# A change to a kernel

A Trainium2 kernel in raw Bass. Each change is traced through the code before it is run; then its result is given, and at the end why.

## The inputs

From the reference program:

~~~python
kernel_name = 'mk_adj_ffn_d1_adj_r2_c8e84a'
_drawn_inputs = setup_inputs
def setup_inputs(seed: int=0):
    np.random.seed(seed)
    _w = jnp.asarray
    def _rec_inputs():
        import jax
        import jax.numpy as jnp
        _gk = jax.random.key(seed)
        x = -0.0002928 + 1 * jax.random.normal(jax.random.fold_in(_gk, 1), (32, 256, 128), jnp.float32)
        _w = (1.0 + jnp.arange(256, dtype=jnp.float32)) ** (-0.5)
        _w = _w / _w.mean()
        _pij = jnp.clip(0.015625 * _w[:, None] * _w[None, :], 0.0, 1.0)
        _a = jax.random.uniform(jax.random.fold_in(_gk, 2), (32, 256, 256)) < _pij
        adj = _a.astype(jnp.int32)
        return (x, adj)
    x, adj = _rec_inputs()
    def _L0_gnn_setup():
        import jax, jax.numpy as jnp
        import numpy as np
        B, N, DIN, DOUT = (16, 512, 128, 128)
        NEG_SLOPE = 0.2
        key = jax.random.key(seed)
        k1, k2, k3, k4 = jax.random.split(key, 4)
        h = jax.random.normal(k1, (B, N, DIN), dtype=jnp.float32)
        adj_mask = jax.random.randint(k2, (B, N, N), 0, 2, dtype=jnp.int32)
        W = jax.random.normal(k3, (DOUT, DIN), dtype=jnp.float32) * (1.0 / np.sqrt(DIN))
        a = jax.random.normal(k4, (2 * DOUT,), dtype=jnp.float32) * (1.0 / np.sqrt(2 * DOUT))
        return {'h': h, 'adj_mask': adj_mask, 'W': W, 'a': a}
    _L0_gnn_all = _L0_gnn_setup()
    _L0_gnn_in = {k: v for k, v in _L0_gnn_all.items() if k in ('W', 'a')}
    del _L0_gnn_all
    def _L0_ffn_setup():
        import jax, jax.numpy as jnp
        import numpy as np
        TOP_K = 2
        LN_EPS = 1e-05
        key = jax.random.key(seed)
        ks = jax.random.split(key, 8)
        B, S, D, E, H = (16, 512, 128, 8, 512)
        x = jax.random.normal(ks[0], (B, S, D), dtype=jnp.float32)
        Wr = jax.random.normal(ks[1], (D, E), dtype=jnp.float32) * 0.1
        br = jnp.zeros((E,), dtype=jnp.float32)
        ln_g = jnp.ones((E, D), dtype=jnp.float32)
        ln_b = jnp.zeros((E, D), dtype=jnp.float32)
        W1 = jax.random.normal(ks[2], (E, D, H), dtype=jnp.float32) * (1.0 / np.sqrt(D))
        b1 = jnp.zeros((E, H), dtype=jnp.float32)
        W2 = jax.random.normal(ks[3], (E, H, D), dtype=jnp.float32) * (1.0 / np.sqrt(H))
        b2 = jnp.zeros((E, D), dtype=jnp.float32)
        return {'x': x, 'Wr': Wr, 'br': br, 'ln_g': ln_g, 'ln_b': ln_b, 'W1': W1, 'b1': b1, 'W2': W2, 'b2': b2}
    _L0_ffn_all = _L0_ffn_setup()
    _L0_ffn_in = {k: v for k, v in _L0_ffn_all.items() if k in ('Wr', 'br', 'ln_g', 'ln_b', 'W1', 'b1', 'W2', 'b2')}
    del _L0_ffn_all
    return {'x': x, 'adj': adj, 'L0_gnn_W': _L0_gnn_in['W'], 'L0_gnn_a': _L0_gnn_in['a'], 'L0_ffn_Wr': _L0_ffn_in['Wr'], 'L0_ffn_br': _L0_ffn_in['br'], 'L0_ffn_ln_g': _L0_ffn_in['ln_g'], 'L0_ffn_ln_b': _L0_ffn_in['ln_b'], 'L0_ffn_W1': _L0_ffn_in['W1'], 'L0_ffn_b1': _L0_ffn_in['b1'], 'L0_ffn_W2': _L0_ffn_in['W2'], 'L0_ffn_b2': _L0_ffn_in['b2']}
def setup_inputs(seed=0):
    import zlib
    import numpy as np
    out = dict(_drawn_inputs(seed))
    spreads = {'L0_ffn_br': (0.0, 0.1),
     'L0_ffn_ln_g': (1.0, 0.2),
     'L0_ffn_ln_b': (0.0, 0.1),
     'L0_ffn_b1': (0.0, 0.1),
     'L0_ffn_b2': (0.0, 0.1)}
    factors = {}
    for name, (base, spread) in spreads.items():
        noise = np.random.default_rng([zlib.crc32(name.encode()), seed]).standard_normal(out[name].shape)
        drawn = base * np.exp(spread * noise) if base else spread * noise
        out[name] = jnp.asarray(drawn.astype(out[name].dtype))
    for name, factor in factors.items():
        out[name] = (out[name] * factor).astype(out[name].dtype)
    return out
~~~

## The kernel

This version passes the check below. Parts that the changes do not touch are left out, as marked.

~~~python
from contextlib import ExitStack
import concourse.bass as bass
from concourse import mybir
F32 = mybir.dt.float32
BF16 = mybir.dt.bfloat16
I32 = mybir.dt.int32
U32 = mybir.dt.uint32
ALU = mybir.AluOpType
ACT = mybir.ActivationFunctionType
AX_X = mybir.AxisListType.X
P = 128
EPS = 1e-5
SLOPE = 0.2
MASKED = -1e36
FLOOR = -1e31
TINY = 1e-30
TOPK = 2
class Chain:
    def __init__(self, engine, s, name, n, per_pass):
        self.engine, self.sem, self.name, self.base, self.per_pass, self.k = engine, s[name], name, n * per_pass, per_pass, 0
    def mark(self, ins):
        self.k += 1
        ins.then_inc(self.sem, 1)
    def wait(self):
        self.engine.wait_ge(self.sem, self.base + self.k)
    def waits(self):
        return self.name, self.base + self.k
    def step(self, ins):
        self.mark(ins)
        yield
        self.wait()
    def close(self):
        assert self.k == self.per_pass, (self.k, self.per_pass)
def weave(*stages):
    stages = [g for g in stages if g is not None]
    while stages:
        for g in list(stages):
            if next(g, stages) is stages:
                stages.remove(g)
class Step:
    def __init__(self, n, slots):
        self.n, self.i, self.u, self.known = n, n // slots, n % slots, True
    @staticmethod
    def of_loop(i, u, slots):
        st = Step(0, slots)
        st.i, st.u, st.known = i + u // slots, u % slots, False
        st.n = slots * i + u
        return st
    def late(self, k):
        return bool(not self.known or self.n >= k)
def gat_moe(nc, x, adj, gat_w, gat_a, wr, br, ln_g, ln_b, w1, b1, w2, b2, out):
    B, N, D = x.shape
    E, _, H = w1.shape
    assert D == P and N == 2 * P and E == 8 and H % P == 0
    HC = H // P
    GS = 2
    TS = GS * N // P
    STEPS = B // GS
    TOK = B * N
    NT = TOK // P
    W = N
    PEELED = 4
    SLOTS2 = 4
    SLOTS3 = 4
    CONSTS = 14
    assert STEPS % 2 == 0 and STEPS > PEELED
    SLOTS = 256
    SC = SLOTS // P
    PB = 512 // SLOTS
    TILES = TOK * TOPK // SLOTS + E
    REGION = TOK + SLOTS
    SPARE = E * REGION
    SPARE_ROWS = E * SLOTS
    ROW = D + 4
    DEST, WGT = D, D + 1
    assert TILES % SLOTS2 == 0
    NP = HC + 3
    WCOLS = H + HC * D + NP
    G_COL = H + HC * D
    B_COL, B1_COL, B2_COL = G_COL + 1, G_COL + 2, G_COL + 2 + HC
    rows_dram = nc.dram_tensor("rows_by_expert", [SPARE + SPARE_ROWS, ROW], F32, kind="Internal").ap()
    y_dram = nc.dram_tensor("weighted_expert_rows", [TOK * TOPK, D], F32, kind="Internal").ap()
    x_t = x.rearrange("b (c p) d -> p (b c) d", p=P)
    adj_t = adj.rearrange("b (c p) j -> p (b c) j", p=P)
    out_t = out.rearrange("b (c p) d -> p (b c) d", p=P)
    y_t = y_dram.rearrange("(t p k) d -> p t (k d)", p=P, k=TOPK)
    with ExitStack() as ctx:
        def sb(name, shape, dt=F32):
            return ctx.enter_context(nc.sbuf_tensor(name, shape, dt))
        def sem(name):
            return ctx.enter_context(nc.semaphore(name))
        bank = [ctx.enter_context(nc.psum_tensor(f"bank{i}", [P, 512], F32)) for i in range(4)]
        pair = ctx.enter_context(nc.psum_tensor("pair", [P, 2, 512], F32))
        hid_a = ctx.enter_context(nc.psum_tensor("hid_a", [P, 2, 512], F32))
        ps_hnT, ps_ej, ps_O, ps_xtT = bank[0], bank[1], bank[2], bank[3]
        ps_Wh = pair[:, :, 0:2 * (D + 1)].rearrange("p b (t c) -> p b t c", c=D + 1)
        ps_PT = hid_a
        ps_logit = bank[3][:, 0:TS * E].rearrange("p (t e) -> p t e", e=E)
        ps_rank = hid_a[:, 1, 0:TS * E].rearrange("p (t e) -> p t e", e=E)
        ps_count = bank[0][:, 0:E]
# ... lines 101 to 103 left out
        ps_y = bank[2]
        ident = sb("ident", [P, P])
        before = sb("before", [P, P], BF16)
        ones_bf = sb("ones_bf", [P, P], BF16)
# ... lines 108 to 115 left out
        wa2_rep = sb("wa2_rep", [P, P])
        wr_sb = sb("wr_sb", [P, E])
        br_sb = sb("br_sb", [P, E])
        prow = sb("prow", [E, NP * P])
# ... lines 120 to 129 left out
        hnT = sb("hnT", [P, TS * P])
        Wh = sb("Wh", [P, 2, TS, D + 1])
        sc = sb("sc", [P, 2, TS, W])
        smax = sb("smax", [P, 2, TS])
# ... lines 134 to 141 left out
        PT = sb("PT", [P, GS, 2, W])
# ... lines 143 to 146 left out
        rstd2 = sb("rstd2", [P, 2, 2, TS])
        xt = sb("xt", [P, TS, D])
        xtT = sb("xtT", [P, TS * P])
        pay = sb("pay", [P, 2, TS, TOPK, ROW])
        logit = sb("logit", [P, 2, TS, E])
        top = sb("top", [P, 2, TOPK, TS])
        cand = sb("cand", [P, 2, TS, E])
        first = sb("first", [P, 2, TS])
        pick = sb("pick", [P, 2, TS, TOPK, E])
        both = sb("both", [P, 2, TS, E], BF16)
        both_sum = sb("both_sum", [P, E])
        seen = sb("seen", [P, E])
        seen_bf = sb("seen_bf", [P, 2, E], BF16)
        slot_of = sb("slot_of", [P, 2, TS, E])
        chosen = sb("chosen", [P, 2, TS, TOPK, E])
        pos = sb("pos", [P, 2, TS, TOPK], I32)
        dlt = sb("dlt", [P, 2, TS])
        ew = sb("ew", [P, 2, TS])
        wden = sb("wden", [P, 2, TS])
        dest = sb("dest", [P, TS, TOPK])
        cnt = sb("cnt", [1, E])
        cnt_up = sb("cnt_up", [1, E], I32)
# ... lines 169 to 190 left out
        s = {n: sem(n) for n in (
            "small_loaded", "wall_loaded", "spare_filled", "consts", "wT_ready", "wT_copied", "wa_ready", "wa_copied",
            "prow_T", "prow_copied", "pads_made",
            "x_loaded0", "x_loaded1", "adj_loaded0", "adj_loaded1",
            "mneg_made", "hn_made", "hnT_ready", "hnT_copied", "ej_ready", "wh_ready", "wh_copied",
            "scores_made", "bias_made", "exps_made", "p_made", "pT0_ready", "pT1_ready", "pT0_copied", "pT1_copied",
            "O_ready", "x1_made", "xt_made", "xn_made", "xn_copied", "xtT_ready", "xtT_copied", "logits_ready",
            "logits_read", "gap_made", "ew_made", "both_made", "rank_ready", "rank_read", "pos_made", "weights_made",
            "dest_made", "dest_next", "scattered0", "scattered1", "dve_a1", "dve_a2", "dve_b1", "dve_b2", "dve_c1", "dve_c2",
            "count_ready", "shift2_made", "res_out2", "res_out3", "ypair_in2", "ypair_in3", "dve_plan", "plan_made", "pads_written",
            "rows_in0", "rows_in1", "rows_in2", "rows_in3", "wexp_in0", "wexp_in1", "wexp_in2", "wexp_in3",
            "meta_made", "var1_made", "var2_made", "rstd1_made", "rstd2_made", "seen_final", "wa2_made", "xT_ready", "xeT_made", "hid_ready", "gelu_made",
            "yT_ready", "yT_made", "y_ready", "yw_made", "y_out0", "y_out1", "y_out2", "y_out3",
            "ypair_in0", "ypair_in1", "osum_made", "res_made", "res_out0", "res_out1")}
        count_regs = {}
        def wait_apart(engine, *waits):
            counts = []
            for j, (name, v) in enumerate(waits):
                if not isinstance(v, int):
                    key = (engine.engine, j)
                    if key not in count_regs:
                        count_regs[key] = engine.alloc_register(f"count{j}")
                    engine.reg_mov(count_regs[key], v)
                    v = engine.snap(count_regs[key])
                counts.append((name, v))
            engine.wait_ge(s["consts"], CONSTS)
            for name, v in counts:
                engine.wait_ge(s[name], v)
        def walk_part1(engine, run):
            for n in range(PEELED):
                run(*(Step(n - k, 2) if n >= k else None for k in range(4)))
            with engine.Fori(PEELED // 2, STEPS // 2) as i:
                for u in range(2):
                    run(*(Step.of_loop(i, u - k, 2) for k in range(4)))
            for n in range(STEPS, STEPS + 3):
                run(*(Step(n - k, 2) if n - k < STEPS else None for k in range(4)))
        def walk_part2(engine, run):
            for n in range(2 * SLOTS2):
                run(*(Step(n - k, SLOTS2) if n >= k else None for k in range(4)))
            with engine.Fori(2, TILES // SLOTS2) as i:
                for u in range(SLOTS2):
                    run(*(Step.of_loop(i, u - k, SLOTS2) for k in range(4)))
            for n in range(TILES, TILES + 3):
                run(*(Step(n - k, SLOTS2) if n - k < TILES else None for k in range(4)))
        block = ctx.enter_context(nc.Block())
        @block.sync
        def _(sp):
            sp.dma_start(gatw_sb[:, :], gat_w).then_inc(s["small_loaded"], 16)
            with nc.allow_non_contiguous_dma(reason="256 numbers"):
                sp.dma_start(gata_sb[:, :], gat_a.rearrange("(k p) -> p k", p=P)).then_inc(s["small_loaded"], 16)
            sp.dma_start(wr_sb[:, :], wr).then_inc(s["small_loaded"], 16)
            sp.dma_start(br_sb[:, :], br.partition_broadcast(P)).then_inc(s["small_loaded"], 16)
            sp.dma_start(prow[:, 0:P], ln_g).then_inc(s["small_loaded"], 16)
# ... lines 244 to 246 left out
            def load_step(st):
                if st.late(2):
                    sp.wait_ge(s["var1_made"], st.n - 1)
                sp.dma_start(xall[:, bass.ds(TS * st.n, TS), :], x_t[:, bass.ds(TS * st.n, TS), :])\
                  .then_inc(s[f"x_loaded{st.u}"], 16)
                if st.late(2):
                    sp.wait_ge(s["mneg_made"], st.n - 1)
                sp.dma_start(adj_sb[:, st.u], adj_t[:, bass.ds(TS * st.n, TS), :]).then_inc(s[f"adj_loaded{st.u}"], 16)
# ... lines 255 to 263 left out
            def store_pads(first_row, done):
                sp.dma_start(rows_dram[bass.ds(first_row, SLOTS), :].rearrange("(p c) r -> p c r", c=SC),
                             pad_rows[:, :, :]).then_inc(s[done], 16)
# ... lines 267 to 272 left out
            for u in range(2):
                sp.wait_ge(s[f"scattered{u}"], 16 * TS * TOPK * (STEPS // 2))
            sp.wait_ge(s["spare_filled"], 16 * E)
            sp.wait_ge(s["pads_written"], 16 * E)
# ... lines 277 to 297 left out
            def load_pair(st):
                if st.late(SLOTS3):
                    sp.wait_ge(s["res_made"], st.n - (SLOTS3 - 1))
                sp.dma_start(ypair[:, st.u], y_t[:, bass.ds(TS * st.n, TS), :]).then_inc(s[f"ypair_in{st.u}"], 16)
# ... lines 302 to 307 left out
        def _(pool):
            done = 0
            def built(ins):
                nonlocal done
                done += 1
                ins.then_inc(s["consts"], 1)
                pool.wait_ge(s["consts"], done)
            built(pool.memset(ident[:, :], 0.0))
            built(pool.affine_select(out=ident[:, :], in_=ident[:, :], compare_op=ALU.not_equal, fill=1.0,
                                     base=0, pattern=[[-1, P]], channel_multiplier=1))
            built(pool.memset(ones_bf[:, :], 1.0))
# ... lines 319 to 324 left out
            built(pool.tensor_copy(iota_t[:, :], count_i[0:1, 0:TILES]))
            built(pool.iota(count_i[:, 0:TS * TOPK], pattern=[[P * TOPK, TS], [1, TOPK]], base=0,
                            channel_multiplier=TOPK))
            built(pool.tensor_copy(dest[:, :, :], count_i[:, 0:TS * TOPK].rearrange("p (t k) -> p t k", k=TOPK)))
            built(pool.memset(seen[:, :], 0.0))
            built(pool.memset(nhalf[:, :, :], -0.5))
            built(pool.memset(pay[:, :, :, :, :], 0.0))
            assert done == CONSTS
            pool.memset(pad_rows[:, :, :], 0.0).then_inc(s["pads_made"], 1)
            pool.wait_ge(s["pads_made"], 1)
            pool.memset(pad_rows[:, :, DEST:DEST + 1].bitcast(I32), TOK * TOPK).then_inc(s["pads_made"], 1)
            def root1(st):
                wait_apart(pool, ("var1_made", st.n + 1))
                pool.tensor_tensor(rstd1[:, st.u], var1[:, st.u], nhalf[:, 0], ALU.pow).then_inc(s["rstd1_made"], 1)
            def root2(st):
                wait_apart(pool, ("var2_made", st.n + 1))
                pool.tensor_tensor(rstd2[:, st.u], var2[:, st.u], nhalf[:, :, :], ALU.pow)\
                    .then_inc(s["rstd2_made"], 1)
            def address(st):
                if st.late(2):
                    wait_apart(pool, (f"scattered{st.u}", 16 * TS * TOPK * st.i))
                pool.tensor_copy(pay[:, st.u, :, :, DEST].bitcast(I32), dest[:, :, :]).then_inc(s["dest_made"], 1)
                wait_apart(pool, ("dest_made", st.n + 1))
                pool.tensor_scalar(dest[:, :, :], dest[:, :, :], float(TS * P * TOPK), None, ALU.add)\
                    .then_inc(s["dest_next"], 1)
                wait_apart(pool, ("dest_next", st.n + 1), ("xn_copied", st.n + 1), ("xn_made", st.n + 1),
                           ("pos_made", st.n + 1), ("weights_made", st.n + 1))
            def send(st, tiles):
                for t in tiles:
                    for k in range(TOPK):
                        pool.indirect_dma_start(
                            out=rows_dram[:, :],
                            out_offset=bass.IndirectOffsetOnAxis(ap=pos[:, st.u, t, k:k + 1], axis=0),
                            in_=pay[:, st.u, t, k, :], in_offset=None).then_inc(s[f"scattered{st.u}"], 16)
            def run(a, b, c, d):
                if a:
                    root1(a)
                if d:
                    send(d, range(TS // 2, TS))
                if c:
                    address(c)
                    send(c, range(TS // 2))
                if b:
                    root2(b)
            walk_part1(pool, run)
            def send_y(r):
                wait_apart(pool, ("yw_made", r.n + 1))
                for c in range(SC):
                    pool.indirect_dma_start(
                        out=y_dram[:, :],
                        out_offset=bass.IndirectOffsetOnAxis(ap=goes_to[:, r.u, c:c + 1], axis=0),
                        in_=yw[:, r.u, c, :], in_offset=None,
                        bounds_check=TOK * TOPK - 1, oob_is_err=False).then_inc(s[f"y_out{r.u}"], 16)
            walk_part2(pool, lambda r0, r1, r2, r3: r3 and send_y(r3))
        @block.scalar
        def _(act):
            act.wait_ge(s["wT_ready"], 1)
            act.copy(wcat[:, 0:D], ps_hnT[:, 0:D]).then_inc(s["wT_copied"], 1)
            def exps(a, tiles):
                for t in tiles:
                    act.activation(ex_hi[:, a.u, t], sc[:, a.u, t], ACT.Exp, bias=bias_hi[:, a.u, t:t + 1])
                    last = act.activation(ex_lo[:, a.u, t], sc[:, a.u, t], ACT.Exp,
                                          bias=bias_lo[:, a.u, t:t + 1], scale=SLOPE)
                last.then_inc(s["exps_made"], 1)
            def normed(b, which, to):
                for t in range(TS):
                    last = act.activation(to[:, t], xall[:, bass.ds(TS * b.n + t, 1), :].rearrange("p a d -> p (a d)"),
                                          ACT.Identity, bias=shift2[:, b.u, which, t:t + 1],
                                          scale=rstd2[:, b.u, which, t:t + 1])
                return last
            def run(a, b, c, d):
                if b:
                    for g in range(GS):
                        act.wait_ge(s[f"pT{g}_ready"], b.n + 1)
                        if b.late(1):
                            act.wait_ge(s["O_ready"], b.n)
                        act.copy(PT[:, g].rearrange("p j i -> p (j i)"), ps_PT[:, g, :]).then_inc(s[f"pT{g}_copied"], 1)
                if c:
                    act.wait_ge(s["gap_made"], c.n + 1)
                    act.activation(ew[:, c.u], dlt[:, c.u], ACT.Exp).then_inc(s["ew_made"], 1)
                if a:
                    act.wait_ge(s["hnT_ready"], a.n + 1)
                    if a.late(1):
                        act.wait_ge(s["wh_ready"], a.n)
                    act.copy(hnT[:, :], ps_hnT[:, :]).then_inc(s["hnT_copied"], 1)
                    act.wait_ge(s["wh_ready"], a.n + 1)
                    if a.late(2):
                        act.wait_ge(s["O_ready"], a.n - 1)
                        act.wait_ge(s["bias_made"], a.n - 1)
                    act.copy(Wh[:, a.u].rearrange("p (b t) c -> p b (t c)", b=2),
                             pair[:, :, 0:2 * (D + 1)]).then_inc(s["wh_copied"], 1)
                    act.wait_ge(s["bias_made"], a.n + 1)
                    act.wait_ge(s["scores_made"], a.n + 1)
                    if a.late(2):
                        act.wait_ge(s["pT1_ready"], a.n - 1)
                        act.wait_ge(s["p_made"], GS * (a.n - 1))
                    exps(a, range(TS // 2))
                if b:
                    wait_apart(act, ("shift2_made", b.n + 1), ("rstd2_made", b.n + 1),
                               *[("xtT_ready", b.n)] * b.late(1))
                    normed(b, 0, xt).then_inc(s["xt_made"], 1)
                if a:
                    exps(a, range(TS // 2, TS))
                if b:
                    act.wait_ge(s["xtT_ready"], b.n + 1)
                    if b.late(1):
                        act.wait_ge(s["logits_ready"], b.n)
                    act.copy(xtT[:, :], ps_xtT[:, :]).then_inc(s["xtT_copied"], 1)
                    if b.late(2):
                        wait_apart(act, (f"scattered{b.u}", 16 * TS * TOPK * b.i))
                    normed(b, 1, pay[:, b.u, :, 0, 0:D]).then_inc(s["xn_made"], 1)
                    act.wait_ge(s["xn_made"], b.n + 1)
                    act.copy(pay[:, b.u, :, 1, 0:D], pay[:, b.u, :, 0, 0:D]).then_inc(s["xn_copied"], 1)
            walk_part1(act, run)
            def gelu(r):
                act.wait_ge(s[f"wexp_in{r.u}"], 16 * (r.i + 1))
                if r.late(2):
                    act.wait_ge(s["yT_ready"], r.n - 1)
                for c in range(HC):
                    if c % PB == 0:
                        act.wait_ge(s["hid_ready"], HC // PB * r.n + c // PB + 1)
                    act.activation(hidT[:, r.u % 2, c], ps_hid[r.u % 2][:, c // PB, bass.ts(c % PB, SLOTS)], ACT.Gelu,
                                   bias=wexp[:, r.u, B1_COL + c:B1_COL + c + 1]).then_inc(s["gelu_made"], 1)
            walk_part2(act, lambda r0, r1, r2, r3: r1 and gelu(r1))
            def store_out(st):
                act.wait_ge(s["res_made"], st.n + 1)
                act.dma_start(out_t[:, bass.ds(TS * st.n, TS), :], res[:, st.u]).then_inc(s[f"res_out{st.u}"], 16)
            for n in range(SLOTS3):
                store_out(Step(n, SLOTS3))
            with act.Fori(1, STEPS // SLOTS3) as i:
                for u in range(SLOTS3):
                    store_out(Step.of_loop(i, u, SLOTS3))
            for u in range(SLOTS3):
                act.wait_ge(s[f"res_out{u}"], 16 * (STEPS // SLOTS3))
        @block.tensor
        def _(pe):
            pe.wait_ge(s["consts"], CONSTS)
            pe.wait_ge(s["small_loaded"], 16 * 8)
            pe.transpose(ps_hnT[:, 0:D], gatw_sb[:, :], ident[:, :]).then_inc(s["wT_ready"], 1)
            pe.matmul(ps_ej[:, 0:2], gatw_sb[:, :], gata_sb[:, :], start=True, stop=True).then_inc(s["wa_ready"], 1)
            for c in range(NP):
                last = pe.transpose(ps_O[:, bass.ts(c, E)], prow[:, bass.ts(c, P)], ident[0:E, 0:E])
            last.then_inc(s["prow_T"], 1)
            pe.wait_ge(s["wT_copied"], 1)
            pe.wait_ge(s["wa_copied"], 1)
            pe.wait_ge(s["prow_copied"], 1)
            def rank(st):
                pe.wait_ge(s["both_made"], st.n + 1)
                pe.wait_ge(s["pT1_copied"], min(st.n + 2, STEPS) if st.known else st.n + 2)
                pe.matmul(ps_rank, before[:, :], both[:, st.u], start=True, stop=False)
                for t in range(TS - 1):
                    pe.matmul(ps_rank[:, t + 1:TS], ones_bf[:, :],
                              both[:, st.u, t].unsqueeze(1).to_broadcast([P, TS - 1 - t, E]), start=False, stop=False)
                pe.matmul(ps_rank, ones_bf[:, :], seen_bf[:, st.u].unsqueeze(1).to_broadcast([P, TS, E]),
                          start=False, stop=True).then_inc(s["rank_ready"], 1)
            def run(a, b, c, d):
                if b:
                    if b.late(2):
                        pe.wait_ge(s["rank_read"], b.n - 1)
                    for g in range(GS):
                        pe.wait_ge(s["p_made"], GS * b.n + g + 1)
                        if b.late(1):
                            pe.wait_ge(s[f"pT{g}_copied"], b.n)
                        for it in range(2):
                            for jc in range(2):
                                last = pe.transpose(ps_PT[:, g, jc * W + it * P:jc * W + (it + 1) * P],
                                                    ex_hi[:, b.u, 2 * g + it, bass.ts(jc, P)], ident[:, :])
                        last.then_inc(s[f"pT{g}_ready"], 1)
                if a:
                    pe.wait_ge(s["hn_made"], a.n + 1)
                    if a.late(1):
                        pe.wait_ge(s["hnT_copied"], a.n)
                    for t in range(TS):
                        last = pe.transpose(ps_hnT[:, bass.ts(t, P)], hn[:, t], ident[:, :])
                    last.then_inc(s["hnT_ready"], 1)
                if c:
                    rank(c)
                if b:
                    pe.wait_ge(s["pT0_copied"], b.n + 1)
                    pe.wait_ge(s["pT1_copied"], b.n + 1)
                    pe.wait_ge(s["wh_copied"], b.n + 1)
                    if b.late(1):
                        pe.wait_ge(s["x1_made"], b.n)
                    for t in range(TS):
                        for jc in range(2):
                            last = pe.matmul(ps_O[:, bass.ts(t, P)], PT[:, t // 2, jc, bass.ts(t % 2, P)],
                                             Wh[:, b.u, 2 * (t // 2) + jc, 0:D], start=(jc == 0), stop=(jc == 1))
                    last.then_inc(s["O_ready"], 1)
                if a:
                    pe.wait_ge(s["hnT_copied"], a.n + 1)
                    if a.late(1):
                        pe.wait_ge(s["scores_made"], a.n)
                    pe.matmul(ps_ej[:, :], wa2_rep[:, :], hnT[:, :], start=True, stop=True).then_inc(s["ej_ready"], 1)
                    if a.late(1):
                        pe.wait_ge(s["wh_copied"], a.n)
                    for t in range(TS):
                        last = pe.matmul(ps_Wh[:, t // 2, t % 2], hnT[:, bass.ts(t, P)], wcat[:, :],
                                         start=True, stop=True)
                    last.then_inc(s["wh_ready"], 1)
                if b:
                    pe.wait_ge(s["xt_made"], b.n + 1)
                    if b.late(1):
                        pe.wait_ge(s["logits_read"], b.n)
                    for t in range(TS):
                        last = pe.transpose(ps_xtT[:, bass.ts(t, P)], xt[:, t], ident[:, :])
                    last.then_inc(s["xtT_ready"], 1)
                    pe.wait_ge(s["xtT_copied"], b.n + 1)
                    for t in range(TS):
                        last = pe.matmul(ps_logit[:, t], xtT[:, bass.ts(t, P)], wr_sb[:, :], start=True, stop=True)
                    last.then_inc(s["logits_ready"], 1)
            walk_part1(pe, run)
            pe.wait_ge(s["seen_final"], 1)
            pe.matmul(ps_count, ones_bf[:, :], seen_bf[:, 0], start=True, stop=True).then_inc(s["count_ready"], 1)
            def run(r0, r1, r2, r3):
                if r0:
                    pe.wait_ge(s[f"rows_in{r0.u}"], 16 * (r0.i + 1))
                    if r0.late(2):
                        pe.wait_ge(s["xeT_made"], r0.n - 1)
                    for c in range(SC):
                        last = pe.transpose(ps_xT[r0.u % 2][:, bass.ts(c, P)],
                                            rows[:, r0.u, c, 0:D], ident[:, :])
                    last.then_inc(s["xT_ready"], 1)
                if r1:
                    pe.wait_ge(s["xeT_made"], r1.n + 1)
                    pe.wait_ge(s[f"wexp_in{r1.u}"], 16 * (r1.i + 1))
                    if r1.late(2):
                        pe.wait_ge(s["gelu_made"], HC * (r1.n - 1))
                    for c in range(HC):
                        last = pe.matmul(ps_hid[r1.u % 2][:, c // PB, bass.ts(c % PB, SLOTS)],
                                         wexp[:, r1.u, bass.ts(c, P)], xeT[:, r1.u % 2], start=True, stop=True)
                        if c % PB == PB - 1:
                            last.then_inc(s["hid_ready"], 1)
                if r2:
                    if r2.late(1):
                        pe.wait_ge(s["yT_made"], r2.n)
                    for c in range(HC):
                        pe.wait_ge(s["gelu_made"], HC * r2.n + c + 1)
                        last = pe.matmul(ps_yT[:, 0:SLOTS], wexp[:, r2.u, H + c * D:H + (c + 1) * D],
                                         hidT[:, r2.u % 2, c], start=(c == 0), stop=(c == HC - 1))
                    last.then_inc(s["yT_ready"], 1)
                if r3:
                    pe.wait_ge(s["yT_made"], r3.n + 1)
                    if r3.late(1):
                        pe.wait_ge(s["yw_made"], r3.n)
                    for c in range(SC):
                        last = pe.transpose(ps_y[:, bass.ts(c, P)],
                                            yT[:, r3.u % 2, bass.ts(c, P)], ident[:, :])
                    last.then_inc(s["y_ready"], 1)
            walk_part2(pe, run)
        @block.vector
        def _(dve):
# ... lines 576 to 583 left out
            dve.tensor_copy(wall[:, :, G_COL:G_COL + NP],
                            ps_O[:, 0:NP * E].rearrange("p (c e) -> p e c", e=E)).then_inc(s["prow_copied"], 1)
            def mask(a):
                wait_apart(dve, (f"adj_loaded{a.u}", 16 * (a.i + 1)),
                           *[("scores_made", a.n - 1)] * a.late(2))
                dve.tensor_scalar(mneg[:, a.u], adj_sb[:, a.u], 0, MASKED, ALU.is_equal, ALU.mult)\
                   .then_inc(s["mneg_made"], 1)
                yield
            def variance_in(a):
                ch = Chain(dve, s, "dve_a1", a.n, 2)
                wait_apart(dve, (f"x_loaded{a.u}", 16 * (a.i + 1)))
                for t in range(TS):
                    last = dve.bn_stats(st1[:, a.u, t], xall[:, bass.ds(TS * a.n + t, 1), :].rearrange("p a d -> p (a d)"))
                ch.mark(last)
                yield
                wait_apart(dve, ch.waits())
                for t in range(TS):
                    last = dve.bn_aggr(mv1[:, a.u, t], st1[:, a.u, t])
                yield from ch.step(last)
                dve.tensor_scalar(var1[:, a.u], mv1[:, a.u, :, 1], EPS, None, ALU.add).then_inc(s["var1_made"], 1)
                ch.close()
            def norm_in(a):
                dve.wait_ge(s["rstd1_made"], a.n + 1)
                if a.late(1):
                    dve.wait_ge(s["hnT_ready"], a.n)
                for t in range(TS):
                    last = dve.tensor_scalar(hn[:, t], xall[:, bass.ds(TS * a.n + t, 1), :].rearrange("p a d -> p (a d)"),
                                             mv1[:, a.u, t, 0:1], rstd1[:, a.u, t:t + 1], ALU.subtract, ALU.mult)
                    if t == TS - 1:
                        last.then_inc(s["hn_made"], 1)
                    yield
            def scores(a):
                ch = Chain(dve, s, "dve_a2", a.n, 2)
                wait_apart(dve, ("mneg_made", a.n + 1), ("ej_ready", a.n + 1),
                           *[("exps_made", 2 * (a.n - 1))] * a.late(2))
                for t in range(TS):
                    last = dve.tensor_tensor_reduce(sc[:, a.u, t], mneg[:, a.u, t], ps_ej[:, bass.ts(t // 2, W)], 1.0,
                                                    -3e38, ALU.add, ALU.max, smax[:, a.u, t:t + 1])
                last.then_inc(s["scores_made"], 1)
                yield
                dve.wait_ge(s["scores_made"], a.n + 1)
                dve.wait_ge(s["wh_copied"], a.n + 1)
                ei = Wh[:, a.u, :, D]
                yield from ch.step(dve.scalar_tensor_tensor(
                    out=vmax[:, a.u], in0=smax[:, a.u], scalar=FLOOR, in1=ei, op0=ALU.max, op1=ALU.add))
                yield from ch.step(dve.scalar_tensor_tensor(
                    out=emax[:, a.u], in0=vmax[:, a.u], scalar=SLOPE, in1=vmax[:, a.u], op0=ALU.mult, op1=ALU.max))
                dve.tensor_tensor(bias_hi[:, a.u], ei, emax[:, a.u], ALU.subtract)
                dve.scalar_tensor_tensor(out=bias_lo[:, a.u], in0=ei, scalar=SLOPE, in1=emax[:, a.u],
                                         op0=ALU.mult, op1=ALU.subtract).then_inc(s["bias_made"], 1)
                ch.close()
            def soften(b):
                ch = Chain(dve, s, "dve_b1", b.n, 2)
                for t in range(TS):
                    if t % 2 == 0:
                        dve.wait_ge(s["exps_made"], 2 * b.n + t // 2 + 1)
                    last = dve.scalar_tensor_tensor(out=ex_hi[:, b.u, t], in0=ex_lo[:, b.u, t], scalar=1.0,
                                                    in1=ex_hi[:, b.u, t], op0=ALU.mult, op1=ALU.max,
                                                    accum_out=rsum[:, b.u, t:t + 1])
                    if t % 2:
                        last.then_inc(s["p_made"], 1)
                    yield
                dve.wait_ge(s["p_made"], GS * (b.n + 1))
                yield from ch.step(dve.tensor_scalar(rsum[:, b.u], rsum[:, b.u], TINY, None, ALU.max))
                yield from ch.step(dve.reciprocal(rinv[:, b.u], rsum[:, b.u]))
                ch.close()
            def x1_of(b):
                return [xall[:, bass.ds(TS * b.n + t, 1), :].rearrange("p a d -> p (a d)") for t in range(TS)]
            def residual(b):
                ch = Chain(dve, s, "dve_b2", b.n, 2)
                dve.wait_ge(s["O_ready"], b.n + 1)
                x1 = x1_of(b)
                for t in range(TS):
                    last = dve.scalar_tensor_tensor(out=x1[t], in0=ps_O[:, bass.ts(t, P)], scalar=rinv[:, b.u, t:t + 1],
                                                    in1=x1[t], op0=ALU.mult, op1=ALU.add)
                last.then_inc(s["x1_made"], 1)
                yield
                wait_apart(dve, ("x1_made", b.n + 1))
                for t in range(TS):
                    last = dve.bn_stats(st2[:, b.u, t], x1[t])
                ch.mark(last)
                yield
                wait_apart(dve, ch.waits())
                for t in range(TS):
                    last = dve.bn_aggr(mv2[:, b.u, t], st2[:, b.u, t])
                yield from ch.step(last)
                var = mv2[:, b.u, :, 1]
                dve.tensor_scalar(var2[:, b.u, 0], var, EPS, None, ALU.add)
                dve.tensor_scalar(var2[:, b.u, 1], var, 1.0 + EPS, EPS * EPS, ALU.mult, ALU.add)\
                   .then_inc(s["var2_made"], 1)
                ch.close()
            def shift_out(b):
                dve.wait_ge(s["rstd2_made"], b.n + 1)
                if b.late(2):
                    dve.wait_ge(s["xn_made"], b.n - 1)
                dve.scalar_tensor_tensor(out=shift2[:, b.u], in0=mv2[:, b.u, :, 0].unsqueeze(1).to_broadcast([P, 2, TS]),
                                         scalar=-1.0, in1=rstd2[:, b.u], op0=ALU.mult, op1=ALU.mult)\
                   .then_inc(s["shift2_made"], 1)
            def choose(c):
                ch = Chain(dve, s, "dve_c1", c.n, 14)
                u = c.u
                def over_e(v):
                    return v.unsqueeze(2).to_broadcast([P, TS, E])
                def over_t(v):
                    return v.unsqueeze(1).to_broadcast([P, TS, E])
                dve.wait_ge(s["logits_ready"], c.n + 1)
                dve.tensor_tensor(logit[:, u], ps_logit, over_t(br_sb[:, :]), ALU.add).then_inc(s["logits_read"], 1)
                yield
                dve.wait_ge(s["logits_read"], c.n + 1)
                for k in range(TOPK):
                    yield from ch.step(dve.tensor_reduce(top[:, u, k], logit[:, u], AX_X, ALU.max))
                    yield from ch.step(dve.tensor_tensor(cand[:, u], logit[:, u], over_e(top[:, u, k]), ALU.is_equal))
                    yield from ch.step(dve.scalar_tensor_tensor(
                        out=cand[:, u], in0=cand[:, u], scalar=-float(E), in1=over_t(iota_e[:, :]),
                        op0=ALU.mult, op1=ALU.add))
                    yield from ch.step(dve.tensor_reduce(first[:, u], cand[:, u], AX_X, ALU.min))
                    yield from ch.step(dve.tensor_tensor(pick[:, u, :, k], cand[:, u], over_e(first[:, u]), ALU.is_equal))
                    if k == 0:
                        yield from ch.step(dve.scalar_tensor_tensor(
                            out=logit[:, u], in0=pick[:, u, :, 0], scalar=MASKED, in1=logit[:, u],
                            op0=ALU.mult, op1=ALU.add))
                dve.tensor_tensor(dlt[:, u], top[:, u, 1], top[:, u, 0], ALU.subtract).then_inc(s["gap_made"], 1)
                if c.late(2):
                    dve.wait_ge(s["rank_ready"], c.n - 1)
                ch.mark(dve.tensor_copy(seen_bf[:, u], seen[:, :]))
                dve.tensor_tensor(both[:, u], pick[:, u, :, 0], pick[:, u, :, 1], ALU.add).then_inc(s["both_made"], 1)
                yield
                dve.wait_ge(s["both_made"], c.n + 1)
                yield from ch.step(dve.tensor_reduce(both_sum[:, :], both[:, u].rearrange("p t e -> p e t"), AX_X, ALU.add))
                yield from ch.step(dve.tensor_tensor(seen[:, :], seen[:, :], both_sum[:, :], ALU.add))
                ch.close()
            def place(c):
                ch = Chain(dve, s, "dve_c2", c.n, 3)
                u = c.u
                dve.wait_ge(s["rank_ready"], c.n + 1)
                dve.tensor_tensor(slot_of[:, u], ps_rank, region0[:, :].unsqueeze(1).to_broadcast([P, TS, E]),
                                  ALU.add).then_inc(s["rank_read"], 1)
                yield
                dve.wait_ge(s["rank_read"], c.n + 1)
                for k in range(TOPK):
                    last = dve.tensor_tensor(chosen[:, u, :, k], slot_of[:, u], pick[:, u, :, k], ALU.mult)
                yield from ch.step(last)
                if c.late(2):
                    dve.wait_ge(s[f"scattered{u}"], 16 * TS * TOPK * c.i)
                with nc.allow_low_precision(reason="rows below 2**24: exact"):
                    dve.tensor_reduce(pos[:, u], chosen[:, u], AX_X, ALU.add).then_inc(s["pos_made"], 1)
                dve.wait_ge(s["ew_made"], c.n + 1)
                yield from ch.step(dve.tensor_scalar(wden[:, u], ew[:, u], 1.0, None, ALU.add))
                yield from ch.step(dve.reciprocal(pay[:, u, :, 0, WGT], wden[:, u]))
                dve.tensor_tensor(pay[:, u, :, 1, WGT], ew[:, u], pay[:, u, :, 0, WGT], ALU.mult)\
                   .then_inc(s["weights_made"], 1)
                ch.close()
            def run(a, b, c, d):
                weave(c and choose(c), a and variance_in(a), b and soften(b), a and mask(a))
                weave(a and norm_in(a))
                weave(b and residual(b), c and place(c))
                weave(a and scores(a))
                if b:
                    shift_out(b)
            walk_part1(dve, run)
            dve.tensor_copy(seen_bf[:, 0], seen[:, :]).then_inc(s["seen_final"], 1)
            dve.wait_ge(s["count_ready"], 1)
            ch = Chain(dve, s, "dve_plan", 0, 12)
            def seq(ch, ins):
                ch.mark(ins)
                ch.wait()
            seq(ch, dve.tensor_copy(cnt[:, :], ps_count[0:1]))
            dve.tensor_tensor(pad_at[:, :], cnt[:, :], region0[0:1, :], ALU.add)
            seq(ch, dve.tensor_scalar(cnt_up[:, :], cnt[:, :], float(SLOTS - 1), None, ALU.add))
            seq(ch, dve.tensor_scalar(ntile_i[:, :], cnt_up[:, :], SLOTS.bit_length() - 1, None,
                                      ALU.logical_shift_right))
            seq(ch, dve.tensor_copy(ends[0][:, :], ntile_i[:, :]))
            for j in range(3):
                w = 1 << j
                dve.tensor_copy(ends[j + 1][:, 0:w], ends[j][:, 0:w])
                seq(ch, dve.tensor_tensor(ends[j + 1][:, w:E], ends[j][:, w:E], ends[j][:, 0:E - w], ALU.add))
            seq(ch, dve.tensor_tensor(past[:, :, :], iota_t[:, :].unsqueeze(2).to_broadcast([1, TILES, E]),
                                      ends[3][:, :].unsqueeze(1).to_broadcast([1, TILES, E]), ALU.is_ge))
            dve.tensor_reduce(tile_e[:, :], past[:, :, :], AX_X, ALU.add)
            seq(ch, dve.tensor_tensor(past_n[:, :, :], past[:, :, :],
                                      ends[0][:, :].unsqueeze(1).to_broadcast([1, TILES, E]), ALU.mult))
            seq(ch, dve.tensor_reduce(tile_j[:, :], past_n[:, :, :], AX_X, ALU.add))
            seq(ch, dve.tensor_tensor(tile_j[:, :], iota_t[:, :], tile_j[:, :], ALU.subtract))
            seq(ch, dve.tensor_scalar(tile_j[:, :], tile_j[:, :], float(SLOTS), None, ALU.mult))
            ch.close()
            dve.tensor_scalar(plan_e[:, :], tile_e[:, :], float(E - 1), None, ALU.min)
            dve.scalar_tensor_tensor(out=plan_row[:, :], in0=tile_e[:, :], scalar=float(REGION), in1=tile_j[:, :],
                                     op0=ALU.mult, op1=ALU.add).then_inc(s["plan_made"], 1)
            def run(r0, r1, r2, r3):
                if r0:
                    dve.wait_ge(s[f"rows_in{r0.u}"], 16 * (r0.i + 1))
                    if r0.late(SLOTS2):
                        dve.wait_ge(s["yw_made"], r0.n - (SLOTS2 - 1))
                    dve.tensor_copy(meta[:, r0.u], rows[:, r0.u, :, DEST:WGT + 1]).then_inc(s["meta_made"], 1)
                    dve.wait_ge(s["xT_ready"], r0.n + 1)
                    dve.wait_ge(s[f"wexp_in{r0.u}"], 16 * (r0.i + 1))
                    if r0.late(2):
                        dve.wait_ge(s["hid_ready"], HC // PB * (r0.n - 1))
                    dve.tensor_scalar(xeT[:, r0.u % 2], ps_xT[r0.u % 2][:, 0:SLOTS],
                                      wexp[:, r0.u, G_COL:G_COL + 1], wexp[:, r0.u, B_COL:B_COL + 1],
                                      ALU.mult, ALU.add).then_inc(s["xeT_made"], 1)
                if r2:
                    dve.wait_ge(s["yT_ready"], r2.n + 1)
                    if r2.late(2):
                        dve.wait_ge(s["y_ready"], r2.n - 1)
                    dve.tensor_scalar(yT[:, r2.u % 2], ps_yT[:, 0:SLOTS],
                                      wexp[:, r2.u, B2_COL:B2_COL + 1], None, ALU.add).then_inc(s["yT_made"], 1)
                if r3:
                    dve.wait_ge(s["y_ready"], r3.n + 1)
                    dve.wait_ge(s["meta_made"], r3.n + 1)
                    if r3.late(SLOTS2):
                        dve.wait_ge(s[f"y_out{r3.u}"], 16 * SC * r3.i)
                    dve.tensor_copy(goes_to[:, r3.u], meta[:, r3.u, :, 0].bitcast(I32))
                    for c in range(SC):
                        last = dve.tensor_scalar(yw[:, r3.u, c],
                                                 ps_y[:, bass.ts(c, P)],
                                                 meta[:, r3.u, c, 1:2], None, ALU.mult)
                    last.then_inc(s["yw_made"], 1)
# ... lines 802 to 817 left out
_INS = ["x", "adj", "L0_gnn_W", "L0_gnn_a", "L0_ffn_Wr", "L0_ffn_br", "L0_ffn_ln_g", "L0_ffn_ln_b",
        "L0_ffn_W1", "L0_ffn_b1", "L0_ffn_W2", "L0_ffn_b2"]
def kernel(**inputs):
# ... lines 821 to 826 left out
    for name in _INS:
        a = _np.ascontiguousarray(inputs[name])
        arrays[f"in_{name}_dram"] = a
        args.append(nc.dram_tensor(f"in_{name}_dram", a.shape, _mybir.dt.from_np(a.dtype), kind="ExternalInput").ap())
    args.append(nc.dram_tensor("out_0_dram", inputs["x"].shape, _mybir.dt.float32, kind="ExternalOutput").ap())
# ... lines 832 to 835 left out
~~~

## The check

Each version is built for the chip and then run in the instruction-level simulator with its race detector on. The run must end, and the outputs must be finite and agree with the reference within bounds. A version can fail by a data race, a semaphore race, a deadlock, NaN or inf, wrong values, a read of memory that it has not written, or a refusal by the build. The simulator fills memory that was never written with NaN and refuses most reads of bytes that still belong to an earlier tile.

## Change 1, to the kernel above

~~~diff
--- before.py
+++ after.py
@@ -357,13 +357,13 @@
                             out_offset=bass.IndirectOffsetOnAxis(ap=pos[:, st.u, t, k:k + 1], axis=0),
                             in_=pay[:, st.u, t, k, :], in_offset=None).then_inc(s[f"scattered{st.u}"], 16)
             def run(a, b, c, d):
+                if d:
+                    address(d)
+                    send(d, range(1))
                 if a:
                     root1(a)
                 if d:
-                    send(d, range(TS // 2, TS))
-                if c:
-                    address(c)
-                    send(c, range(TS // 2))
+                    send(d, range(1, TS))
                 if b:
                     root2(b)
             walk_part1(pool, run)
@@ -393,6 +393,10 @@
                                           scale=rstd2[:, b.u, which, t:t + 1])
                 return last
             def run(a, b, c, d):
+                if c:
+                    wait_apart(act, ("shift2_made", c.n + 1), ("rstd2_made", c.n + 1),
+                               *[("xtT_ready", c.n)] * c.late(1))
+                    normed(c, 0, xt).then_inc(s["xt_made"], 1)
                 if b:
                     for g in range(GS):
                         act.wait_ge(s[f"pT{g}_ready"], b.n + 1)
@@ -400,13 +404,22 @@
                             act.wait_ge(s["O_ready"], b.n)
                         act.copy(PT[:, g].rearrange("p j i -> p (j i)"), ps_PT[:, g, :]).then_inc(s[f"pT{g}_copied"], 1)
                 if c:
-                    act.wait_ge(s["gap_made"], c.n + 1)
-                    act.activation(ew[:, c.u], dlt[:, c.u], ACT.Exp).then_inc(s["ew_made"], 1)
+                    act.wait_ge(s["xtT_ready"], c.n + 1)
+                    if c.late(1):
+                        act.wait_ge(s["logits_ready"], c.n)
+                    act.copy(xtT[:, :], ps_xtT[:, :]).then_inc(s["xtT_copied"], 1)
                 if a:
                     act.wait_ge(s["hnT_ready"], a.n + 1)
                     if a.late(1):
                         act.wait_ge(s["wh_ready"], a.n)
                     act.copy(hnT[:, :], ps_hnT[:, :]).then_inc(s["hnT_copied"], 1)
+                if c:
+                    if c.late(2):
+                        wait_apart(act, (f"scattered{c.u}", 16 * TS * TOPK * c.i))
+                    normed(c, 1, pay[:, c.u, :, 0, 0:D]).then_inc(s["xn_made"], 1)
+                    act.wait_ge(s["xn_made"], c.n + 1)
+                    act.copy(pay[:, c.u, :, 1, 0:D], pay[:, c.u, :, 0, 0:D]).then_inc(s["xn_copied"], 1)
+                if a:
                     act.wait_ge(s["wh_ready"], a.n + 1)
                     if a.late(2):
                         act.wait_ge(s["O_ready"], a.n - 1)
@@ -419,22 +432,11 @@
                         act.wait_ge(s["pT1_ready"], a.n - 1)
                         act.wait_ge(s["p_made"], GS * (a.n - 1))
                     exps(a, range(TS // 2))
-                if b:
-                    wait_apart(act, ("shift2_made", b.n + 1), ("rstd2_made", b.n + 1),
-                               *[("xtT_ready", b.n)] * b.late(1))
-                    normed(b, 0, xt).then_inc(s["xt_made"], 1)
+                if c:
+                    act.wait_ge(s["gap_made"], c.n + 1)
+                    act.activation(ew[:, c.u], dlt[:, c.u], ACT.Exp).then_inc(s["ew_made"], 1)
                 if a:
                     exps(a, range(TS // 2, TS))
-                if b:
-                    act.wait_ge(s["xtT_ready"], b.n + 1)
-                    if b.late(1):
-                        act.wait_ge(s["logits_ready"], b.n)
-                    act.copy(xtT[:, :], ps_xtT[:, :]).then_inc(s["xtT_copied"], 1)
-                    if b.late(2):
-                        wait_apart(act, (f"scattered{b.u}", 16 * TS * TOPK * b.i))
-                    normed(b, 1, pay[:, b.u, :, 0, 0:D]).then_inc(s["xn_made"], 1)
-                    act.wait_ge(s["xn_made"], b.n + 1)
-                    act.copy(pay[:, b.u, :, 1, 0:D], pay[:, b.u, :, 0, 0:D]).then_inc(s["xn_copied"], 1)
             walk_part1(act, run)
             def gelu(r):
                 act.wait_ge(s[f"wexp_in{r.u}"], 16 * (r.i + 1))
@@ -490,6 +492,13 @@
                                 last = pe.transpose(ps_PT[:, g, jc * W + it * P:jc * W + (it + 1) * P],
                                                     ex_hi[:, b.u, 2 * g + it, bass.ts(jc, P)], ident[:, :])
                         last.then_inc(s[f"pT{g}_ready"], 1)
+                if c:
+                    pe.wait_ge(s["xt_made"], c.n + 1)
+                    if c.late(1):
+                        pe.wait_ge(s["logits_read"], c.n)
+                    for t in range(TS):
+                        last = pe.transpose(ps_xtT[:, bass.ts(t, P)], xt[:, t], ident[:, :])
+                    last.then_inc(s["xtT_ready"], 1)
                 if a:
                     pe.wait_ge(s["hn_made"], a.n + 1)
                     if a.late(1):
@@ -498,18 +507,10 @@
                         last = pe.transpose(ps_hnT[:, bass.ts(t, P)], hn[:, t], ident[:, :])
                     last.then_inc(s["hnT_ready"], 1)
                 if c:
-                    rank(c)
-                if b:
-                    pe.wait_ge(s["pT0_copied"], b.n + 1)
-                    pe.wait_ge(s["pT1_copied"], b.n + 1)
-                    pe.wait_ge(s["wh_copied"], b.n + 1)
-                    if b.late(1):
-                        pe.wait_ge(s["x1_made"], b.n)
+                    pe.wait_ge(s["xtT_copied"], c.n + 1)
                     for t in range(TS):
-                        for jc in range(2):
-                            last = pe.matmul(ps_O[:, bass.ts(t, P)], PT[:, t // 2, jc, bass.ts(t % 2, P)],
-                                             Wh[:, b.u, 2 * (t // 2) + jc, 0:D], start=(jc == 0), stop=(jc == 1))
-                    last.then_inc(s["O_ready"], 1)
+                        last = pe.matmul(ps_logit[:, t], xtT[:, bass.ts(t, P)], wr_sb[:, :], start=True, stop=True)
+                    last.then_inc(s["logits_ready"], 1)
                 if a:
                     pe.wait_ge(s["hnT_copied"], a.n + 1)
                     if a.late(1):
@@ -522,16 +523,18 @@
                                          start=True, stop=True)
                     last.then_inc(s["wh_ready"], 1)
                 if b:
-                    pe.wait_ge(s["xt_made"], b.n + 1)
+                    pe.wait_ge(s["pT0_copied"], b.n + 1)
+                    pe.wait_ge(s["pT1_copied"], b.n + 1)
+                    pe.wait_ge(s["wh_copied"], b.n + 1)
                     if b.late(1):
-                        pe.wait_ge(s["logits_read"], b.n)
+                        pe.wait_ge(s["x1_made"], b.n)
                     for t in range(TS):
-                        last = pe.transpose(ps_xtT[:, bass.ts(t, P)], xt[:, t], ident[:, :])
-                    last.then_inc(s["xtT_ready"], 1)
-                    pe.wait_ge(s["xtT_copied"], b.n + 1)
-                    for t in range(TS):
-                        last = pe.matmul(ps_logit[:, t], xtT[:, bass.ts(t, P)], wr_sb[:, :], start=True, stop=True)
-                    last.then_inc(s["logits_ready"], 1)
+                        for jc in range(2):
+                            last = pe.matmul(ps_O[:, bass.ts(t, P)], PT[:, t // 2, jc, bass.ts(t % 2, P)],
+                                             Wh[:, b.u, 2 * (t // 2) + jc, 0:D], start=(jc == 0), stop=(jc == 1))
+                    last.then_inc(s["O_ready"], 1)
+                if c:
+                    rank(c)
             walk_part1(pe, run)
             pe.wait_ge(s["seen_final"], 1)
             pe.matmul(ps_count, ones_bf[:, :], seen_bf[:, 0], start=True, stop=True).then_inc(s["count_ready"], 1)
@@ -734,12 +737,12 @@
                    .then_inc(s["weights_made"], 1)
                 ch.close()
             def run(a, b, c, d):
-                weave(c and choose(c), a and variance_in(a), b and soften(b), a and mask(a))
-                weave(a and norm_in(a))
-                weave(b and residual(b), c and place(c))
-                weave(a and scores(a))
-                if b:
-                    shift_out(b)
+                if c:
+                    shift_out(c)
+                weave(b and soften(b), a and variance_in(a), a and mask(a))
+                weave(a and norm_in(a), c and choose(c))
+                weave(a and scores(a), b and residual(b))
+                weave(c and place(c))
             walk_part1(dve, run)
             dve.tensor_copy(seen_bf[:, 0], seen[:, :]).then_inc(s["seen_final"], 1)
             dve.wait_ge(s["count_ready"], 1)
~~~

### Trace

1. The diff, in order.
 - Pool `run`: `address` and `send` move from c (part in d) wholly to d; `root1(a)` now follows `address(d)` and one tile of sends. Touches `pay`, `dest`, `pos`, `scattered0/1`, `dest_made`.
 - Scalar `run`: `normed(…, 0, xt)`, the `xtT` copy, `normed(…, 1, pay…)` and the copy inside `pay` move from b to c; the `ew` exp moves between the two `exps` halves. Touches `xt`, `xtT`, `pay`, `ew`, bank 3.
 - Tensor `run`: the xt transposes and logits move from b to c, on either side of the hnT transposes; O moves behind Wh; `rank(c)` goes last. Touches banks 0, 2, 3, `pair`, `hid_a`.
 - Vector `run`: `shift_out` moves to c and goes first; `choose(c)` is woven with `norm_in(a)`; `scores(a)` with `residual(b)`; `place(c)` stands alone.

2. Numbers. B = 32 and GS = 2 give STEPS = 16, TS = 4. Trip n runs a = n, b = n−1, c = n−2, d = n−3; trips 0 to 3 are peeled, 4 to 15 lie in the `Fori`, 16 to 18 drain.

3. Pool: can `root1(a)` be held up by `address(d)`? It waits `("xn_copied", st.n + 1)`, `("pos_made", st.n + 1)` and `("weights_made", st.n + 1)` for d = n−3. Those come from the scalar and vector trips n−1, where c was n−3. At n = 3, d = 0 and the three counts of 1 come from trip 2. No instruction of trip n is needed, so `root1(a)` is reached provided trip n−1 ended.

4. `pay` reuse: the scalar engine writes slot c.u behind `scattered{c.u}` at `16 * TS * TOPK * c.i`. For c = 2 that is 128, all 8 scatters of step 0. Pool issues those in trip 3, the write is in trip 4, and the wait asks for the full increments. The Trainium skill says that only the full count of 16 per DMA means the data has landed, and the value asked for is the total of every DMA sent so far in that slot. Closed.

5. `hid_a` bank 1, shared by `ps_PT[:, 1]` and `ps_rank`: `rank(c)` waits `pT1_copied` at c.n+2 = n, so step b = n−1 has been copied out. The next trip's PT transposes (b = n) wait `rank_read` at n−1, which covers steps 0 to n−2 = c. In trip 17, `min(17, 16)` gives 16, the last copy. Closed.

6. Bank 3, `ps_xtT` and `ps_logit`: the transposes for c wait `logits_read` at c.n, so the logits of c−1 have been read; the logits wait `xtT_copied` at c.n+1, so the transposed data has left. Closed as to ordering of data.

7. Trips 0 and 1 by hand.
 - Trip 0 runs stage a only: `variance_in(0)`, `mask(0)`, `norm_in(0)`, hnT, ej, Wh, `scores(0)`, exps. With `c` None, `weave(a and norm_in(a), c and choose(c))` drops the second stage.
 - Trip 1 adds b = 0. Does `weave(a and scores(a), b and residual(b))` block? Its first round emits `("ej_ready", 2)`, then `dve.wait_ge(s["O_ready"], 1)`. On the tensor queue O(0) follows ej(1) and Wh(1). Wh(1) waits `wh_copied` 1, from trip 0. O(0) waits `pT0_copied`, `pT1_copied` and `wh_copied` at 1. None of these needs the rest of `scores(1)`. The scalar engine copies PT, hnT and Wh of trip 1 before it waits `bias_made` 2. So O(0) completes and trip 1 ends. `root2(0)` on Pool then gets `var2_made` 1.

8. Trip 2: a = 2, b = 1, c = 0. The vector engine emits `shift_out(0)` (`rstd2_made` 1, from trip 1), then soften, variance and mask. `soften(1)` needs `exps_made` up to 4, from trip 1's scalar work. So `p_made` reaches 4.

9. Next is `weave(a and norm_in(a), c and choose(c))`. Does choose's first wait hold back `norm_in`? `weave` calls `next(g, stages)` on each generator in turn, and each call emits instructions up to the next `yield`.
 - Round 1, `norm_in(2)`: `dve.wait_ge(s["rstd1_made"], 3)`, `dve.wait_ge(s["hnT_ready"], 2)`, the `tensor_scalar` for t = 0, then `yield`.
 - Round 1, `choose(0)`: `dve.wait_ge(s["logits_ready"], c.n + 1)`, that is 1, then the `logit` add, then `yield`.
 - Rounds 2 to 4: t = 1, 2, 3 of `norm_in(2)`. Only t = 3 carries `last.then_inc(s["hn_made"], 1)`, which takes `hn_made` to 3.
 The vector stream therefore has the wait for `logits_ready` ≥ 1 ahead of the increment of `hn_made` to 3. The weave interleaves emission in one stream; it does not let the engine pass a blocked wait. The Trainium skill describes the vector queue as strict FIFO.

10. Tensor stream of trip 2, as the diff leaves it:
 - PT transposes of b = 1.
 - `pe.wait_ge(s["xt_made"], 1)`, xt transposes of c = 0, `xtT_ready` to 1.
 - `pe.wait_ge(s["hn_made"], a.n + 1)`, that is 3, then the hnT transposes.
 - `pe.wait_ge(s["xtT_copied"], 1)`, the logits matmuls, `logits_ready` to 1.
 The only increments of `logits_ready` are on that last matmul, and this is the first of them: trips 0 and 1 have no c. It lies behind the wait for `hn_made` 3.

11. Can anything break the ring? `hn_made` is incremented only in `norm_in`; trips 0 and 1 gave 2. The vector engine needs `logits_ready` 1 first; the tensor engine needs `hn_made` 3 first. The Trainium skill lets the tensor engine pull weight loads ahead, but matmuls start and complete in program order, and a semaphore wait in the stream stands before both. The scalar engine does deliver `xtT_copied` 1, as its xtT copy precedes its wait `hnT_ready` 3, but that does not help: the tensor queue never reaches that wait. The scalar engine then stops at `hnT_ready` 3, and Pool at `root2(1)`, which waits `var2_made` 2 from a `residual(1)` that is never reached. All four stop.

12. Is the old version subject to the same ring? There `choose(c)` was woven ahead of `norm_in(a)`, but the logits it awaited belonged to the previous trip's stage b and lay before this trip's `hn_made` wait. Moving the logits to c put producer and consumer into one trip, and weaving placed the consumer's wait inside `norm_in`.

13. Does another fault come earlier? In trips 0 and 1 the moved tensor blocks keep their waits: O(0) has `wh_copied` and both `pT` waits, and bank 2's earlier contents (`prow_T`) have been read under `prow_copied`. ej(1) waits `scores_made` 1, and hn is rewritten behind `hnT_ready`. In trip 2 the `xt` write is behind `shift2_made` and `rstd2_made` at 1, and `xtT` has no earlier reader. No unordered access was found before the stop. Operand forms are unchanged, so no new build refusal appears.

14. Weighing: the ring of steps 9 to 11 is met on every schedule, in trip 2, the first trip with both a and c. The other places checked closed. The forecast is a hang: the vector engine at `logits_ready` ≥ 1, the tensor engine at `hn_made` ≥ 3.

Verdict before the run: it deadlocks (chance of passing: 2 in 100).

### Result

The version deadlocked.

~~~text
DeadlockException: Deadlock detected!
simulate(): machine quiescent with 19 timeline(s) still parked — deadlock:
  core 0 I-1152: parked on SemWait { wait: SyncWait { sync_type: semaphore, id: 117, ant_name: Some("hnT_ready"), wait_mode: sem_ge_imm, wait_value: Some(3), wait_reg: None }, receive_overhead_ns: 4 }
  core 0 I-1757: parked on SemWait { wait: SyncWait { sync_type: semaphore, id: 116, ant_name: Some("hn_made"), wait_mode: sem_ge_imm, wait_value: Some(3), wait_reg: None }, receive_overhead_ns: 12 }
  core 0 I-2558: parked on SemWait { wait: SyncWait { sync_type: semaphore, id: 137, ant_name: Some("logits_ready"), wait_mode: sem_ge_imm, wait_value: Some(1), wait_reg: None }, receive_overhead_ns: 7 }
[cut]
~~~

## Trying a fix

Steps 9 to 11 already found this fault. I-2558, parked on `logits_ready` 3's predecessor count 1, is the vector wait in `choose(0)`; I-1757 on `hn_made` 3 is the tensor wait; I-1152 on `hnT_ready` 3 is the scalar wait. The printed message is cut after these three.

~~~diff
--- before.py
+++ after.py
@@ -741,5 +741,6 @@
                     shift_out(c)
                 weave(b and soften(b), a and variance_in(a), a and mask(a))
-                weave(a and norm_in(a), c and choose(c))
+                weave(a and norm_in(a))
+                weave(c and choose(c))
                 weave(a and scores(a), b and residual(b))
                 weave(c and place(c))
~~~

All four `norm_in` instructions, with the `hn_made` increment, now precede the `logits_ready` wait, so the hnT transposes and then the logits can run. `choose(c)` still precedes `place(c)`, and its chain counts 14 as before. The risk is a hidden fault in later trips. `rstd2` reuse is behind `xn_copied`, `hid_a` reuse behind `rank_read`, and the waits of `residual`, `rank` and the `ew` exp have producers that do not wait on them. Chance of passing: 90 in 100.

The patched version passed the check.

The pass confirms that splitting the one weave opens the ring in the simulator; the patched version was not run on a chip. It cures the fault and keeps every move between stages, giving up only the interleaving of `norm_in(a)` with `choose(c)`. In the cause, "`logits_ready` 3's predecessor count 1" is wrong: I-2558 waits for `logits_ready` at 1. Placing the tensor engine's logits block before its hnT transposes would also break the ring.

## Why change 1 failed

The rule is in-order streams: the vector queue is strict FIFO, and matmuls start in program order. In the original, `choose` preceded `norm_in` as a whole, but its logits came from the previous trip's stage b, so they lay ahead of this trip's hnT transposes. A chip would hang too (not run).

The trace in hindsight. Step 9 decided it, by unrolling `weave` into a single vector stream. Step 10 supplied the opposite order on the tensor engine, and step 11 closed the ring. The patched version keeps the scalar, tensor and Pool reorderings, so its pass agrees with the closings of steps 3 to 6 in the simulator, without settling them for a chip.

To carry over. When a producer is moved into the same trip as its consumer, or generators are woven into one engine's stream, write out the emitted order of each engine. Check that no wait precedes, in its own stream, an increment that the awaited producer needs first, whether directly or through other engines.
